# A change to a kernel

A Trainium2 kernel in Tile for eight cores. Each change is traced through the code before it is run; then its result is given, and at the end why.

## The inputs

From the reference program:

~~~python
kernel_name = 'mk_early_fusion_d1_tok_img1024_r4_10bf60'
~~~

The reference program's inputs, by name, type and shape, before any split over the cores:

~~~text
x: bfloat16 [32, 256, 64, 2]
txt: bfloat16 [32, 77, 256]
L0_tok_log_dt: bfloat16 [256]
L0_tok_inv_A_real: bfloat16 [256, 64]
L0_tok_A_imag: bfloat16 [256, 64]
L0_tok_B_ri: bfloat16 [256, 64, 2]
L0_attn_w_attn: bfloat16 [256, 768]
L0_attn_b_attn: bfloat16 [768]
L0_attn_w_proj: bfloat16 [256, 256]
L0_attn_b_proj: bfloat16 [256]
L0_ffn_ln_g: bfloat16 [256]
L0_ffn_ln_b: bfloat16 [256]
L0_ffn_bn_g: bfloat16 [256]
L0_ffn_bn_b: bfloat16 [256]
L0_ffn_bn_mean: bfloat16 [256]
L0_ffn_bn_var: bfloat16 [256]
L0_ffn_Wr: bfloat16 [256, 8]
L0_ffn_br: bfloat16 [8]
L0_ffn_W_down: bfloat16 [8, 256, 64]
L0_ffn_b_down: bfloat16 [8, 64]
L0_ffn_W_up: bfloat16 [8, 64, 256]
L0_ffn_b_up: bfloat16 [8, 256]
~~~

## The kernel

This version passes the check below.

~~~python
from contextlib import ExitStack
import concourse.bass as bass
from concourse import mybir
from concourse.libnrt import PhysicalAddress
from concourse.replica_groups import get_dma_mask_from_physical, logical_to_physical_core_id
ALU = mybir.AluOpType
AF = mybir.ActivationFunctionType
F32 = mybir.dt.float32
BF = mybir.dt.bfloat16
U32 = mybir.dt.uint32
I32 = mybir.dt.int32
ET = mybir.EngineType
PSUM = bass.MemoryType.PSUM
MESH = ("core_a", "core_b", "hbm")
GROUPS = [list(range(8))]
S = 333
SP = 384
NB = 4
CH = [(0, 128), (128, 128), (256, 77)]
PW = 666
LS = 2.0**-28
DMAX = 4e27
RMAX = 4e26
POFF = [0, 333, 538]
EPS = 1e-5
def input_shard_spec():
    return {
        "x": (None, MESH, None, None),
        "txt": (MESH, None, None),
        "L0_tok_log_dt": (MESH,),
        "L0_tok_inv_A_real": (MESH, None),
        "L0_tok_A_imag": (MESH, None),
        "L0_tok_B_ri": (MESH, None, None),
    }
def kernel(tc, ins, outs):
    nc = tc.nc
    V, G, A, T = nc.vector, nc.gpsimd, nc.scalar, nc.tensor
    out = outs[0]
    st = ExitStack()
    cp = st.enter_context(tc.tile_pool(name="const", bufs=1))
    wk = st.enter_context(tc.tile_pool(name="work", bufs=2))
    def ct(name, shape, dt=BF):
        return cp.tile(shape, dt, name=name)
    mm = T.matmul
    A.preload_act_table_set("natural_log_exp_and_others")
    eps1 = ct("eps1", [128, 1], F32)
    V.memset(eps1[:], EPS)
    eps2 = ct("eps2", [128, 1], F32)
    V.memset(eps2[:], EPS * EPS)
    P0 = ct("P0", [32, 257])
    xn = ct("xn", [128, 8, 128])
    xv = ins["x"][:, :, :, :].rearrange("c h n r -> (c h) (n r)").rearrange("(t p) f -> p t f", p=128)
    nc.sync.dma_start(out=P0[:, 0:64], in_=ins["L0_tok_inv_A_real"][:, :])
    nc.scalar.dma_start(out=P0[:, 256:257], in_=ins["L0_tok_log_dt"][:].unsqueeze(1))
    nc.sync.dma_start(out=P0[:, 64:128], in_=ins["L0_tok_A_imag"][:, :])
    nc.scalar.dma_start(out=P0[:, 128:256], in_=ins["L0_tok_B_ri"][:, :, :].rearrange("h n r -> h (n r)"))
    nc.sync.dma_start(out=xn[:, 0:4, :], in_=xv[:, 0:4, :])
    nc.scalar.dma_start(out=xn[:, 4:8, :], in_=xv[:, 4:8, :])
    wa = ct("wa", [128, 2, 768])
    nc.sync.dma_start(out=wa[:], in_=ins["L0_attn_w_attn"][:, :].rearrange("(k p) c -> p k c", p=128))
    txn = ct("txn", [77, NB, 256])
    nc.sync.dma_start(out=txn[:], in_=ins["txt"][:, :, :].rearrange("c s d -> s c d"))
    wp = ct("wp", [128, 2, 256])
    nc.sync.dma_start(out=wp[:], in_=ins["L0_attn_w_proj"][:, :].rearrange("(k p) c -> p k c", p=128))
    wd = ct("wd", [128, 2, 8, 64])
    for k in range(2):
        nc.sync.dma_start(out=wd[:, k], in_=ins["L0_ffn_W_down"][:, k * 128 : (k + 1) * 128, :].rearrange("e p h -> p e h"))
    wu = ct("wu", [65, 8, 256])
    nc.sync.dma_start(out=wu[0:64], in_=ins["L0_ffn_W_up"][:, :, :].rearrange("e h d -> h e d"))
    idf = ct("idf", [128, 128], F32)
    G.memset(idf[:], 1.0)
    G.affine_select(idf[:], idf[:], pattern=[[1, 128]], compare_op=ALU.is_equal, fill=0.0, base=0, channel_multiplier=-1)
    idb = ct("idb", [128, 128])
    G.tensor_copy(idb[:], idf[:])
    vecs = ["L0_attn_b_proj", "L0_ffn_ln_g", "L0_ffn_ln_b", "L0_ffn_bn_g", "L0_ffn_bn_b", "L0_ffn_bn_mean", "L0_ffn_bn_var"]
    vrow = ct("vrow", [20, 128])
    for i, n in enumerate(vecs):
        nc.gpsimd.dma_start(out=vrow[2 * i : 2 * i + 2, :], in_=ins[n][:].rearrange("(k p) -> k p", p=128))
    nc.gpsimd.dma_start(out=vrow[14:20, :], in_=ins["L0_attn_b_attn"][:].rearrange("(k p) -> k p", p=128))
    bdr = ct("bdr", [8, 64])
    nc.gpsimd.dma_start(out=bdr[:], in_=ins["L0_ffn_b_down"][:, :])
    wr = ct("wr", [128, 2, 8])
    nc.gpsimd.dma_start(out=wr[:], in_=ins["L0_ffn_Wr"][:, :].rearrange("(k p) e -> p k e", p=128))
    brb = ct("brb", [128, 8])
    nc.gpsimd.dma_start(out=brb[:], in_=ins["L0_ffn_br"][:].unsqueeze(0).to_broadcast([128, 8]))
    nc.gpsimd.dma_start(out=wu[64:65], in_=ins["L0_ffn_b_up"][:, :].unsqueeze(0))
    o256 = ct("o256", [128, 128])
    G.memset(o256[:], 1.0 / 256)
    cO = ct("cO", [128, 128])
    G.memset(cO[:], -1.0 / 256)
    cI = ct("cI", [128, 128])
    G.tensor_tensor(cI[:], idb[:], cO[:], op=ALU.add)
    o256f = ct("o256f", [128, 128], F32)
    G.memset(o256f[:], 1.0 / 256)
    ones1 = ct("ones1", [128, 1])
    G.memset(ones1[:], 1.0 / 256)
    onesp = ct("onesp", [128, 2, 32])
    G.memset(onesp[:], 0.0)
    G.memset(onesp[:, 0, 0:16], 1.0)
    G.memset(onesp[:, 1, 16:32], 1.0)
    iota8 = ct("iota8", [128, 8], F32)
    G.iota(iota8[:], pattern=[[1, 8]], base=0, channel_multiplier=0, allow_small_or_imprecise_dtypes=True)
    msk = ct("msk", [128, 2], F32)
    mrow = ct("mrow", [128, 8, 16], F32)
    G.memset(mrow[:], 0.0)
    G.memset(mrow[:, 0:8:2, :], 1.0)
    hT = ct("hT", [128, 2, NB, SP])
    G.memset(hT[:, :, :, S:SP], 0.0)
    PT = [ct(f"PT{i}", [128, 2, PW]) for i in range(6)]
    flg = ct("flg", [128, 3, 2 * NB], F32)
    bad = ct("bad", [128, 1], I32)
    xTs, kTs, h2s, hids = [], [], [], []
    for i in range(2):
        xTs.append(ct(f"xT{i}", [128, 2, SP]))
        G.memset(xTs[i][:, :, S:SP], 0.0)
        kTs.append(ct(f"kT{i}", [128, 2, 2, SP]))
        G.memset(kTs[i][:, :, :, S:SP], 0.0)
        h2s.append(ct(f"h2{i}", [128, 2, SP]))
        G.memset(h2s[i][:, :, S:SP], 0.0)
        hids.append(ct(f"hid{i}", [65, SP]))
        G.memset(hids[i][:, S:SP], 0.0)
    send = ct("send", [128, 8, 256])
    recv = ct("recv", [128, 8, 256])
    rgat = [ct(f"rgat{b}", [128, 8, 3, 256]) for b in range(NB)]
    ok = ct("ok", [128, 16], F32)
    G.memset(ok[:], 0.0)
    okall = ct("okall", [128, 8, 16], F32)
    idle = ct("idle", [128, 8, 16], F32)
    was = ct("was", [128, 2, 768])
    vT = ct("vT", [128, 20], F32)
    vTb = ct("vTb", [128, 20])
    bp2 = ct("bp2", [128, 2], F32)
    wds = ct("wds", [128, 2, 8, 65])
    G.memset(wds[:, :, :, 64:65], 0.0)
    gw = ct("gw", [128, 2, 512])
    bd2 = ct("bd2", [65, 8], F32)
    wrf = ct("wrf", [128, 2, 8], F32)
    brf = ct("brf", [128, 8], F32)
    def rsqrt(dst, v, n, tag, bias=None):
        t = wk.tile([128, n], F32, name="ln" + tag)
        if bias is None:
            A.activation(t[:], v, AF.Ln)
        else:
            A.activation(t[:], v, AF.Ln, bias=bias)
        A.activation(dst, t[:], AF.Exp, scale=-0.5)
    with tc.tile_pool(name="psA", bufs=1, space=PSUM) as pa, tc.tile_pool(name="wkA", bufs=1) as wa_pool:
        def at(name, shape, dt=F32):
            return wa_pool.tile(shape, dt, name=name)
        dt_ = at("dt_", [32, 1])
        A.activation(dt_[:], P0[:, 256:257], AF.Exp)
        eA = at("eA", [32, 64])
        A.activation(eA[:], P0[:, 0:64], AF.Exp)
        D = at("D", [32, 4, 64])
        m1 = at("m1", [32, 64])
        b2 = at("b2", [32, 64])
        t0 = at("t0", [32, 64])
        t1 = at("t1", [32, 64])
        V.tensor_scalar(b2[:], P0[:, 64:128], dt_[:], 0.5, op0=ALU.mult, op1=ALU.mult)
        V.tensor_tensor(t1[:], b2[:], b2[:], op=ALU.mult)
        V.tensor_scalar(m1[:], eA[:], dt_[:], 0.5, op0=ALU.mult, op1=ALU.mult)
        V.tensor_scalar(m1[:], m1[:], 1.0, None, op0=ALU.add)
        V.tensor_tensor(t0[:], m1[:], m1[:], op=ALU.mult)
        V.tensor_tensor(t0[:], t0[:], t1[:], op=ALU.add)
        V.reciprocal(t0[:], t0[:])
        V.scalar_tensor_tensor(D[:, 1], b2[:], -2.0, t0[:], op0=ALU.mult, op1=ALU.mult)
        V.tensor_tensor(t1[:], m1[:], t0[:], op=ALU.mult)
        V.tensor_scalar(D[:, 0], t1[:], 2.0, -1.0, op0=ALU.mult, op1=ALU.add)
        V.tensor_copy(D[:, 2:4], P0[:, 128:256].rearrange("p (n r) -> p r n", r=2))
        psD = pa.tile([128, 4, 16], F32, name="psD")
        for k in (2, 3, 0, 1):
            for hh in range(2):
                mm(psD[64 * hh : 64 * hh + 64, k, :], D[:, k, :], idf[0:32, 16 * hh : 16 * hh + 16], start=True, stop=True)
        X = at("X", [128, 3, 17, 16])
        V.memset(X[:, 1, 0, :], 1.0)
        V.memset(X[:, 0, 0, :], 0.0)
        V.memset(X[:, 2, 0, :], 0.0)
        V.tensor_copy(X[:, 1:3, 1, :], psD[:, 0:2, :])
        V.tensor_scalar(X[:, 0, 1, :], psD[:, 1, :], -1.0, None, op0=ALU.mult)
        BB = at("BB", [128, 2, 16])
        V.tensor_scalar(BB[:], psD[:, 2:4, :], 2.0, None, op0=ALU.mult)
        BL = at("BL", [128, 2, 2, 16], BF)
        V.tensor_copy(BL[:, 0], BB[:])
        u0 = at("u0", [128, 2, 16, 16])
        u1 = at("u1", [128, 2, 16, 16])
        def double(Z, base, m):
            a0, a1 = base, base + m
            r = Z[:, 1, a1 - 1, :].unsqueeze(1).unsqueeze(1).to_broadcast([128, 2, m, 16])
            i = Z[:, 2, a1 - 1, :].unsqueeze(1).unsqueeze(1).to_broadcast([128, 2, m, 16])
            V.tensor_tensor(u0[:, :, 0:m, :], Z[:, 1:3, a0:a1, :], r, op=ALU.mult)
            V.tensor_tensor(u1[:, :, 0:m, :], Z[:, 0:2, a0:a1, :], i, op=ALU.mult)
            V.tensor_tensor(Z[:, 1:3, a1 : a1 + m, :], u0[:, :, 0:m, :], u1[:, :, 0:m, :], op=ALU.add)
            V.tensor_scalar(Z[:, 0, a1 : a1 + m, :], Z[:, 2, a1 : a1 + m, :], -1.0, None, op0=ALU.mult)
        for m in (1, 2, 4, 8):
            double(X, 1, m)
        Q = at("Q", [128, 2, 3, 16, 8], BF)
        for g in range(2):
            A.activation(Q[:, g], X[:, :, 0:16, 8 * g : 8 * g + 8], AF.Copy)
        Y = at("Y", [128, 3, 8, 16])
        V.tensor_copy(Y[:, :, 0, :], X[:, :, 16, :])
        for m in (1, 2, 4):
            double(Y, 0, m)
        PB = at("PB", [128, 2, 2, 8, 8], BF)
        for g in range(2):
            V.tensor_copy(PB[:, g], Y[:, 1:3, :, 8 * g : 8 * g + 8])
        VT = [at(f"VT{g}", [128, 2, 8, 128], BF) for g in range(2)]
        tA = [at(f"tA{g}", [128, 7, 32, 8], BF) for g in range(2)]
        tB = [at(f"tB{g}", [128, 7, 32, 8], BF) for g in range(2)]
        def outer(E, g, a0, a1):
            n = a1 - a0
            q12 = Q[:, g, 1:3].rearrange("p r b h -> p (r b) h").unsqueeze(1).to_broadcast([128, n, 32, 8])
            q01 = Q[:, g, 0:2].rearrange("p r b h -> p (r b) h").unsqueeze(1).to_broadcast([128, n, 32, 8])
            pr = PB[:, g, 0, a0 - 1 : a1 - 1, :].unsqueeze(2).to_broadcast([128, n, 32, 8])
            pi = PB[:, g, 1, a0 - 1 : a1 - 1, :].unsqueeze(2).to_broadcast([128, n, 32, 8])
            sl = slice(a0 - 1, a1 - 1)
            E.tensor_tensor(tA[g][:, sl], q12, pr, op=ALU.mult)
            E.tensor_tensor(tB[g][:, sl], q01, pi, op=ALU.mult)
            tv = [t[:, sl].rearrange("p a (r b) h -> p a r (b h)", r=2) for t in (tA[g], tB[g])]
            E.tensor_tensor(VT[g][:, :, a0:a1].rearrange("p r a f -> p a r f"), tv[0], tv[1], op=ALU.add)
        psC = pa.tile([128, 2, 32, 16], F32, name="psC")
        for t in range(8):
            for ri in range(2):
                for hh in range(2):
                    lhs = xn[:, t, :].rearrange("p (n r) -> p r n", r=2)[:, ri, :]
                    rhs = idb[:].rearrange("p (c h) -> p c h", h=32)[:, :, 16 * hh : 16 * hh + 16]
                    mm(psC[64 * hh : 64 * hh + 64, ri, 4 * t : 4 * t + 4, :], lhs, rhs, start=True, stop=True)
        C3 = at("C3", [128, 3, 32, 16], BF)
        A.activation(C3[:, 1:3], psC[:], AF.Copy)
        A.activation(C3[:, 0], psC[:, 1], AF.Copy, scale=-1.0)
        GG = at("GG", [128, 2, 64, 16], BF)
        gA = at("gA", [128, 2, 64, 16], BF)
        gB = at("gB", [128, 2, 64, 16], BF)
        def gmul(E, lt, hs):
            n = hs.stop - hs.start
            br_ = BL[:, lt, 0, hs].unsqueeze(1).to_broadcast([128, 64, n])
            bi_ = BL[:, lt, 1, hs].unsqueeze(1).to_broadcast([128, 64, n])
            E.tensor_tensor(gA[:, lt, :, hs], C3[:, 1:3].rearrange("p r c h -> p (r c) h")[:, :, hs], br_, op=ALU.mult)
            E.tensor_tensor(gB[:, lt, :, hs], C3[:, 0:2].rearrange("p r c h -> p (r c) h")[:, :, hs], bi_, op=ALU.mult)
            E.tensor_tensor(GG[:, lt, :, hs], gA[:, lt, :, hs], gB[:, lt, :, hs], op=ALU.add)
        gmul(G, 0, slice(0, 16))
        w0 = at("w0", [128, 2, 16])
        w1 = at("w1", [128, 2, 16])
        V.tensor_tensor(w0[:], BB[:], Y[:, 1, 7, :].unsqueeze(1).to_broadcast([128, 2, 16]), op=ALU.mult)
        V.tensor_tensor(w1[:], BB[:], Y[:, 2, 7, :].unsqueeze(1).to_broadcast([128, 2, 16]), op=ALU.mult)
        V.tensor_tensor(BL[:, 1, 0], w0[:, 0], w1[:, 1], op=ALU.add)
        V.tensor_tensor(BL[:, 1, 1], w0[:, 1], w1[:, 0], op=ALU.subtract)
        for g in range(2):
            A.activation(VT[g][:, :, 0], Q[:, g, 1:3].rearrange("p r b h -> p r (b h)"), AF.Copy)
        def px(shape, dt=F32):
            return pa.tile(shape, dt, name="px", tag="px")
        psv = px([128, 20])
        mm(psv[:], vrow[:], idb[0:20, 0:20], start=True, stop=True)
        A.activation(vT[:], psv[:], AF.Copy)
        A.activation(vTb[:], psv[:], AF.Copy)
        psm = px([128, 1])
        mm(psm[:], mrow[:].rearrange("p a b -> p (a b)"), o256f[:, 0:1], start=True, stop=True)
        V.tensor_scalar(msk[:, 0:1], psm[:], 2.0, None, op0=ALU.mult)
        V.tensor_scalar(msk[:, 1:2], psm[:], -2.0, 1.0, op0=ALU.mult, op1=ALU.add)
        for k in range(2):
            for n in range(2):
                ps = px([128, 384])
                for kk in range(2):
                    mm(ps[:], (cI if k == kk else cO)[:], wa[:, kk, 384 * n : 384 * n + 384], start=(kk == 0), stop=(kk == 1))
                A.activation(was[:, k, 384 * n : 384 * n + 384], ps[:], AF.Copy)
        psX = px([128, 2, NB, 78], BF)
        for b in range(NB):
            for k in range(2):
                T.transpose(psX[:, k, b, 0:77], txn[:, b, 128 * k : 128 * k + 128], idb[0:77, 0:77])
        A.activation(hT[:, :, :, 256:S], psX[:, :, :, 0:77], AF.Copy)
        for k in range(2):
            A.activation(gw[:, k], wd[:, k].rearrange("p e h -> p (e h)"), AF.Copy, scale=vT[:, 2 + k : 3 + k])
        V1 = [ct(f"V1_{b}", [128, 3, 768]) for b in range(2)]
        for b in range(2):
            A.activation(V1[b][:], vT[:, 0:1].unsqueeze(1).to_broadcast([128, 3, 768]), AF.Copy, scale=0.0)
        outer(V, 0, 1, 8)
        gmul(V, 1, slice(0, 8))
        outer(G, 1, 5, 8)
        outer(V, 1, 1, 5)
        gmul(V, 1, slice(8, 16))
        psK = [[pa.tile([128, 8, 2, 32], F32, name=f"psK{g}{hh}") for hh in range(2)] for g in range(2)]
        for g in range(2):
            for h in range(8):
                for ri in range(2):
                    for hh in range(2):
                        ps = slice(64 * hh, 64 * hh + 64)
                        mm(
                            psK[g][hh][:, h],
                            VT[g][ps, ri].rearrange("p a (b h) -> p h (a b)", h=8)[:, h],
                            GG[ps, :, 32 * ri : 32 * ri + 32, 8 * g + h],
                            start=(ri == 0),
                            stop=(ri == 1),
                        )
            for hh in range(2):
                o = send[:].rearrange("p s f -> p (s f)").rearrange("p (dc l h) -> p dc l h", l=2, h=32)
                o = o[:, :, :, 16 * hh + 8 * g : 16 * hh + 8 * g + 8]
                i = psK[g][hh][:].rearrange("p h l c -> p c l h")
                if hh == 0:
                    A.activation(o, i, AF.Copy)
                else:
                    V.tensor_copy(o, i)
    cc = st.enter_context(tc.collective(replica_groups=GROUPS, shared_outs=[recv[:], okall[:], idle[:]] + [r[:] for r in rgat], sems=3 + 2 * NB))
    inc = cc.remote_dma_broadcast_einops(recv[:], send[:], remote_sem=cc.sems[0], rearrange="R p S f -> S p R f")
    cc.wait_inc(cc.sems[0], inc, acquire=[recv[:]])
    sc = st.enter_context(tc.tile_pool(name="sc", bufs=2, space=PSUM))
    pv = st.enter_context(tc.tile_pool(name="pv", bufs=1, space=PSUM))
    mp = st.enter_context(tc.tile_pool(name="mp", bufs=2, space=PSUM))
    def mtile(shape, dt=F32):
        return mp.tile(shape, dt, name="mt", tag="mt")
    def square(src, tag, eng=V):
        sq = wk.tile([128, 2, SP], BF, name="sq" + tag)
        eng.tensor_tensor(sq[:], src, src, op=ALU.mult)
        return sq
    def stats(pairs, tag, second):
        nb = len(pairs)
        n = 3 * nb
        ps = mtile([128, 2, n])
        for i, (t, q) in enumerate(pairs):
            for j in range(3):
                for w, x in ((0, t), (1, q)):
                    for k in range(2):
                        mm(ps[:, w, 3 * i + j : 3 * i + j + 1], x[:, k, 128 * j : 128 * j + 128], ones1[:], start=(k == 0), stop=(k == 1))
        sm = wk.tile([128, 2, n], F32, name="sm" + tag)
        V.tensor_copy(sm[:], ps[:])
        v = wk.tile([128, n], F32, name="va" + tag)
        V.tensor_tensor(v[:], sm[:, 0], sm[:, 0], op=ALU.mult)
        V.tensor_tensor(v[:], sm[:, 1], v[:], op=ALU.subtract)
        rb = wk.tile([128, n], BF, name="rb" + tag)
        if second:
            V.tensor_scalar(v[:], v[:], 0.0, 1.0 + EPS, op0=ALU.max, op1=ALU.mult)
        else:
            V.tensor_scalar(v[:], v[:], 0.0, None, op0=ALU.max)
        return rb, lambda: rsqrt(rb[:], v[:], n, tag, bias=eps2[:] if second else eps1[:])
    def spread(rb, i):
        R = mtile([128, S])
        for j, (s0, w) in enumerate(CH):
            mm(R[:, s0 : s0 + w], rb[:, 3 * i + j : 3 * i + j + 1].to_broadcast([128, 128]), idb[:, 0:w], start=True, stop=True)
        return R
    def unpack(b):
        V.tensor_copy(
            hT[:, :, b, 0:256].rearrange("p l (r h) -> p l r h", h=32),
            recv[:].rearrange("p r (c l h) -> p c l r h", c=NB, l=2)[:, b],
        )
    qTs = {}
    rbs = {}
    prepared = []
    def late_prep():
        for k in range(2):
            ps = mtile([128, 512])
            for kk in range(2):
                mm(ps[:], (cI if k == kk else cO)[:], gw[:, kk], start=(kk == 0), stop=(kk == 1))
            A.activation(wds[:, k, :, 0:64], ps[:].rearrange("p (e h) -> p e h", h=64), AF.Copy)
        yield 2
        psb = mtile([128, 2])
        for m in range(2):
            for k in range(2):
                mm(psb[:, m : m + 1], wp[:, k, 128 * m : 128 * m + 128], vTb[:, 18 + k : 19 + k], start=(k == 0), stop=(k == 1))
        V.tensor_tensor(bp2[:], psb[:], vT[:, 0:2], op=ALU.add)
        yield 2
        psbd = mtile([64, 8])
        mm(psbd[:], bdr[:], idb[0:8, 0:8], start=True, stop=False, skip_group_check=True)
        for e in range(8):
            for k in range(2):
                mm(psbd[:, e : e + 1], wd[:, k, e, :], vTb[:, 4 + k : 5 + k], start=False, stop=(e == 7 and k == 1), skip_group_check=True)
        V.memset(bd2[64:65, :], 1.0)
        V.tensor_copy(bd2[0:64, :], psbd[:])
        yield 2
        bns = wk.tile([128, 2], F32, name="bns")
        V.tensor_scalar(bns[:], vT[:, 12:14], EPS, None, op0=ALU.add)
        rsqrt(bns[:], bns[:], 2, "bn")
        V.tensor_tensor(bns[:], bns[:], vT[:, 6:8], op=ALU.mult)
        yield 2
        cv = wk.tile([128, 2], F32, name="cv")
        V.tensor_tensor(cv[:], vT[:, 4:6], vT[:, 10:12], op=ALU.subtract)
        V.tensor_tensor(cv[:], cv[:], bns[:], op=ALU.mult)
        V.tensor_tensor(cv[:], cv[:], vT[:, 8:10], op=ALU.add)
        yield 2
        gbn = wk.tile([128, 2], F32, name="gbn")
        V.tensor_tensor(gbn[:], bns[:], vT[:, 2:4], op=ALU.mult)
        wr32 = wk.tile([128, 2, 8], F32, name="wr32")
        V.tensor_copy(wr32[:], wr[:])
        gwr = wk.tile([128, 2, 8], F32, name="gwr")
        for k in range(2):
            V.tensor_scalar(gwr[:, k], wr32[:, k], gbn[:, k : k + 1], None, op0=ALU.mult)
        yield 2
        psr = mtile([128, 16])
        for k in range(2):
            mm(psr[:, 0:8], o256f[:], gwr[:, k], start=(k == 0), stop=(k == 1))
        for k in range(2):
            V.tensor_tensor(wrf[:, k], gwr[:, k], psr[:, 0:8], op=ALU.subtract)
        V.tensor_scalar(wrf[:], wrf[:], 1.0 / S, None, op0=ALU.mult)
        yield 2
        psr2 = mtile([128, 8])
        for k in range(2):
            mm(psr2[:], cv[:, k : k + 1].to_broadcast([128, 128]), wr32[:, k], start=(k == 0), stop=(k == 1))
        V.tensor_tensor(brf[:], psr2[:], brb[:], op=ALU.add)
        yield 2
        prepared.append(True)
    def stats_rest():
        sqs = []
        for b in range(1, NB):
            sqs.append((hT[:, :, b, :], square(hT[:, :, b, :], str(b), G)[:]))
            yield 1
        yield 2
        rb, root = stats(sqs, "r", False)
        root()
        yield 4
        for b in range(1, NB):
            rbs[b] = (rb, b - 1)
    def pre(b):
        h = hT[:, :, b, :]
        xT, kT, v1 = xTs[b % 2], kTs[b % 2], V1[b % 2]
        R = spread(*rbs[b])
        V.tensor_tensor(xT[:, :, 0:S], h[:, :, 0:S], R[:].unsqueeze(1).to_broadcast([128, 2, S]), op=ALU.mult)
        qT = wk.tile([128, 2, S], BF, name="qT")
        kf = wk.tile([128, 2, S], BF, name="kf")
        qTs[b] = qT
        yield 3
        for m in (0, 2, 1, 3):
            ps = mtile([128, S])
            for k in range(2):
                mm(ps[:], was[:, k, 128 * m : 128 * m + 128], xT[:, k, 0:S], start=(k == 0), stop=(k == 1))
            bias = vT[:, 14 + m : 15 + m]
            if m < 2:
                V.tensor_scalar(qT[:, m], ps[:], bias, None, op0=ALU.add)
            else:
                V.tensor_scalar(kf[:, m - 2], ps[:], bias, None, op0=ALU.add)
                for par in range(2):
                    V.tensor_scalar(kT[:, m - 2, par, 0:S], kf[:, m - 2], msk[:, par : par + 1], None, op0=ALU.mult)
            yield 1
        for j in range(3):
            ps = mtile([128, 256])
            for k in range(2):
                mm(ps[:], xT[:, k, 128 * j : 128 * j + 128], was[:, k, 512:768], start=(k == 0), stop=(k == 1))
            V.tensor_copy(
                v1[:, j].rearrange("p (g t c) -> p g t c", t=2, c=48)[:, :, :, 0:16],
                ps[:].rearrange("p (g t d) -> p g t d", t=2, d=16),
            )
            yield 1
    def pt(b, u):
        return PT[(8 * b + u) % 6]
    def operands(b, u):
        half = u // 4
        qT, kT = qTs[b], kTs[b % 2]
        hp = (0, 4, 1, 5)[u % 4]
        ops = []
        for hd in (hp, hp + 2):
            rs = slice(32 * (hd // 2), 32 * (hd // 2) + 32)
            ops.append((kT[rs, half, hd % 2, :], qT[rs, half, :], (32 * (hd // 2), 0)))
        return ops
    sss = {}
    def scores(t):
        b, u, part = t // 16, t % 16 // 2, t % 2
        ops = operands(b, u)
        ss = sss[t] = sc.tile([128, 2, 512], F32, name="ss", tag="sc")
        if part == 0:
            for i, (kk, qq, tp) in enumerate(ops):
                mm(ss[:, i, 0:S], kk[:, 0:128], qq, start=True, stop=True, tile_position=tp)
            return
        for i, (kk, qq, tp) in enumerate(ops):
            mm(ss[:, i, 0:205], kk[:, 128:256], qq[:, 128:S], start=True, stop=True, tile_position=tp)
        for i, (kk, qq, tp) in enumerate(ops):
            mm(ss[:, i, 205:282], kk[:, 256:384], qq[:, 256:S], start=True, stop=True, tile_position=tp)
    def exps(t):
        b, u, part = t // 16, t % 16 // 2, t % 2
        P, ss = pt(b, u), sss.pop(t)
        if part == 0:
            A.activation(P[:, :, 0:S], ss[:, :, 0:S], AF.Exp, scale=0.25)
            return
        A.activation(P[:, :, S : S + 282], ss[:, :, 0:282], AF.Exp, scale=0.25)
        blk = P[:].rearrange("p i (c w) -> p i c w", c=2)[:, :, :, 0:128]
        G.affine_select(blk, blk, pattern=[[0, 2], [0, 2], [1, 128]], compare_op=ALU.is_ge, fill=0.0, base=0, channel_multiplier=-1)
        blk = P[0:77, :, 538:615]
        G.affine_select(blk, blk, pattern=[[0, 2], [1, 77]], compare_op=ALU.is_ge, fill=0.0, base=0, channel_multiplier=-1)
    pvs = {}
    order = [0]
    aTs = {}
    def weigh(b, half, par, chunks):
        v1 = V1[b % 2]
        for c in chunks:
            s0, w = CH[c]
            for nd in "ND":
                for g in range(4):
                    P = pt(b, 4 * half + 2 * par + g // 2)[0:w, g % 2, POFF[c] : POFF[c] + S - s0]
                    o = 96 * (4 * half + g) + 32 * par
                    mm(
                        pvs[nd][32 * g : 32 * g + 32, s0:S],
                        v1[0:w, c, o : o + 32] if nd == "N" else onesp[0:w, par],
                        P,
                        start=(par == 0 and c == 0),
                        stop=(par == 1 and c == 2),
                        tile_position=(0, 32 * g),
                        skip_group_check=True,
                    )
    def close(b, half, par):
        yield 3
        i = 2 * b + half
        while order[0] < 2 * i + par:
            yield -1
        if par == 0:
            pvs["N"] = pv.tile([128, S], F32, name="pvN")
            pvs["D"] = pv.tile([128, S], F32, name="pvD")
        weigh(b, half, par, (0, 1, 2))
        if par == 0:
            order[0] += 1
            return
        if half == 0:
            aTs[b] = wk.tile([128, 2, S], BF, name="aT")
        ln_ = wk.tile([128, S], F32, name="lnD")
        V.tensor_scalar(ln_[:], pvs["D"][:], DMAX, None, op0=ALU.min, op1=ALU.max, accum_out=flg[:, 0, i : i + 1])
        yield 4
        A.activation(ln_[:], ln_[:], AF.Ln, scale=LS)
        rec = wk.tile([128, S], F32, name="rec")
        A.activation(rec[:], ln_[:], AF.Exp, scale=-1.0, accum_out=flg[:, 1, i : i + 1])
        yield 2
        V.scalar_tensor_tensor(
            aTs[b][:, half], pvs["N"][:], LS, rec[:], op0=ALU.mult, op1=ALU.mult, accum_out=flg[:, 2, i : i + 1]
        )
        order[0] += 1
        if half == 1:
            add(finish(b), 1 if b == NB - 1 else 2)
            if b == NB - 1:
                add(share_flags(), 2)
    def share_flags():
        yield 3
        good = wk.tile([128, 3, 2 * NB], F32, name="good")
        V.tensor_tensor(good[:, 2], flg[:, 2], flg[:, 2], op=ALU.mult)
        V.tensor_scalar(good[:, 0], flg[:, 0], 0.9 * DMAX, None, op0=ALU.is_lt)
        V.tensor_scalar(good[:, 1], flg[:, 1], RMAX, None, op0=ALU.is_lt)
        V.tensor_scalar(good[:, 2], good[:, 2], 1e37, None, op0=ALU.is_lt)
        gsum = wk.tile([128, 1], F32, name="gsum")
        V.tensor_reduce(gsum[:], good[:], axis=mybir.AxisListType.XY, op=ALU.add)
        yield 3
        ps = mtile([128, 1])
        mm(ps[:], o256f[:], gsum[:], start=True, stop=True)
        V.tensor_copy(ok[:, 0:1], ps[:])
        inc = cc.remote_dma_broadcast_einops(okall[:], ok[:], remote_sem=cc.sems[1 + 2 * NB], repeat="R p f -> S p R f")
        cc.wait_inc(cc.sems[1 + 2 * NB], inc, acquire=[okall[:]])
        yield 8
        tot = wk.tile([128, 1], F32, name="tot")
        V.tensor_reduce(tot[:], okall[:].rearrange("p r f -> p (r f)"), axis=mybir.AxisListType.X, op=ALU.add)
        V.tensor_scalar(bad[:], tot[:], 8.0 * 6 * NB * 128 / 256 - 0.25, None, op0=ALU.is_lt)
    def attend(b):
        qT, kT, v1 = qTs[b], kTs[b % 2], V1[b % 2]
        aT = aTs[b] = wk.tile([128, 2, S], BF, name="aT")
        for half in range(2):
            pn = pv.tile([128, S], F32, name="pvN")
            for hd in range(8):
                g, par = hd // 2, hd % 2
                rs = slice(32 * g, 32 * g + 32)
                for j, (s0, w) in enumerate(CH):
                    ps = mtile([128, S])
                    mm(ps[0:w, :], qT[rs, half, s0 : s0 + w], kT[rs, half, par, 0:S], start=True, stop=True, tile_position=(32 * g, 0))
                    sx = wk.tile([128, S], F32, name="lnD")
                    V.tensor_copy(sx[0:w], ps[0:w])
                    G.affine_select(sx[0:w], sx[0:w], pattern=[[-1, S]], compare_op=ALU.is_ge, fill=-40000.0, base=s0, channel_multiplier=1)
                    mx = wk.tile([128, 1], F32, name="nm")
                    V.tensor_reduce(mx[0:w], sx[0:w], axis=mybir.AxisListType.X, op=ALU.max)
                    V.tensor_scalar(mx[0:w], mx[0:w], -0.25, None, op0=ALU.mult)
                    den = wk.tile([128, 1], F32, name="gs")
                    pr = wk.tile([128, S], F32, name="rec")
                    A.activation(pr[0:w], sx[0:w], AF.Exp, scale=0.25, bias=mx[0:w], accum_out=den[0:w])
                    V.reciprocal(den[0:w], den[0:w])
                    pb = wk.tile([128, 2, S], BF, name="kf")
                    V.tensor_scalar(pb[0:w, 0], pr[0:w], den[0:w], None, op0=ALU.mult)
                    for c, (t0_, kw) in enumerate(CH):
                        pt_ = mtile([128, 128], BF)
                        T.transpose(pt_[0:kw, 0:w], pb[0:w, 0, t0_ : t0_ + kw], idb[0:w, 0:w])
                        V.tensor_copy(PT[c][0:kw, 0, s0 : s0 + w], pt_[0:kw, 0:w])
                for c, (_, kw) in enumerate(CH):
                    o = 96 * (4 * half + g) + 32 * par
                    mm(
                        pn[32 * g : 32 * g + 32, :],
                        v1[0:kw, c, o : o + 32],
                        PT[c][0:kw, 0, 0:S],
                        start=(par == 0 and c == 0),
                        stop=(par == 1 and c == 2),
                        tile_position=(0, 32 * g),
                        skip_group_check=True,
                    )
            V.tensor_copy(aT[:, half], pn[:])
    def finish(b):
        yield 3
        while not prepared:
            yield -1
        yield from ffn(b, rgat)
        yield 2
        gather(b, rgat, 1)
    def ffn(b, bufs):
        h, h2, hid, aT = hT[:, :, b, :], h2s[b % 2], hids[b % 2], aTs[b]
        for m in range(2):
            ps = mtile([128, S])
            for k in range(2):
                mm(ps[:], wp[:, k, 128 * m : 128 * m + 128], aT[:, k, :], start=(k == 0), stop=(k == 1))
            V.scalar_tensor_tensor(h2[:, m, 0:S], ps[:], bp2[:, m : m + 1], h[:, m, 0:S], op0=ALU.add, op1=ALU.add)
            yield 1
        sq = square(h2[:], "2")
        yield 2
        rb, root = stats([(h2[:], sq[:])], "2", True)
        yield 4
        root()
        yield 3
        R2 = spread(rb, 0)
        hr = wk.tile([128, 2, S], BF, name="hr")
        xs = wk.tile([128, 2], F32, name="xs")
        for k in range(2):
            V.scalar_tensor_tensor(hr[:, k], h2[:, k, 0:S], 1.0, R2[:], op0=ALU.mult, op1=ALU.mult, accum_out=xs[:, k : k + 1])
        yield 3
        psl = mtile([128, 8])
        for k in range(2):
            mm(psl[:], xs[:, k : k + 1].to_broadcast([128, 128]), wrf[:, k], start=(k == 0), stop=(k == 1))
        lg = wk.tile([128, 8], F32, name="lg")
        V.tensor_tensor(lg[:], psl[:], brf[:], op=ALU.add)
        mx = wk.tile([128, 8], F32, name="mx")
        ix = wk.tile([128, 8], U32, name="ix")
        V.max(mx[:], lg[:])
        V.max_index(ix[:], mx[:], lg[:])
        nm = wk.tile([128, 1], F32, name="nm")
        V.tensor_scalar(nm[:], mx[:, 0:1], -1.0, None, op0=ALU.mult)
        ixf = wk.tile([128, 1], F32, name="ixf")
        V.tensor_copy(ixf[:], ix[:, 0:1])
        yield 4
        ex = wk.tile([128, 8], F32, name="ex")
        gs = wk.tile([128, 1], F32, name="gs")
        A.activation(ex[:], lg[:], AF.Exp, bias=nm[:], accum_out=gs[:])
        yield 1
        gate = wk.tile([128, 1], F32, name="gate")
        V.reciprocal(gate[:], gs[:])
        oh = wk.tile([65, 8], F32, name="oh")
        V.tensor_scalar(oh[:], iota8[0:65, :], ixf[0:65, :], gate[0:65, :], op0=ALU.is_equal, op1=ALU.mult)
        gb = wk.tile([65, 1], F32, name="gb")
        ohx = wk.tile([65, 8], F32, name="ohx")
        V.scalar_tensor_tensor(ohx[:], oh[:], 1.0, bd2[:], op0=ALU.mult, op1=ALU.mult, accum_out=gb[:])
        e_ = nc.values_load(ix[0:1, 0:1], engines=[ET.PE], min_val=0, max_val=7)
        psh = mtile([65, S])
        wdf = wds[:].rearrange("p k e h -> p k (e h)")
        for k in range(2):
            mm(psh[:], wdf[:, k, bass.ds(e_ * 65, 65)], hr[:, k, :], start=(k == 0), stop=(k == 1))
        yield 1
        A.activation(hid[:, 0:S], psh[:], AF.Relu, bias=gb[:], scale=gate[0:65, :])
        yield 2
        wuf = wu[:].rearrange("p e d -> p (e d)")
        for j in range(3):
            pso = mtile([128, 256])
            js = slice(128 * j, 128 * j + 128)
            for k in range(2):
                mm(pso[:, 128 * k : 128 * k + 128], h2[:, k, js], idb[:], start=(k == 0), stop=False, skip_group_check=True)
            mm(pso[:], hid[:, js], wuf[:, bass.ds(e_ * 256, 256)], start=False, stop=True, skip_group_check=True)
            V.tensor_copy(bufs[b][:, 0, j], pso[:])
            yield 1
    def gather(b, bufs, first):
        sem = cc.sems[first + b]
        g = bufs[b]
        for arm in tc.SwitchCoreId([ET.Pool, ET.SP]):
            rank = arm.logical % 8
            base = arm.logical - rank
            tgt = logical_to_physical_core_id(base, arm.node_id_4)
            tp = PhysicalAddress.from_phys(tgt, node_id=arm.node_id_4)
            if rank != 0:
                mask = get_dma_mask_from_physical(arm.pa.phys, tgt)
                cc.remote_dma(
                    g[:, rank].rearrange("p j d -> p (j d)"),
                    g[:, 0].rearrange("p j d -> p (j d)"),
                    remote_sem=sem,
                    pid=tp.pnc,
                    routing_id=tp.rid,
                    dma_engine_mask=mask,
                )
            else:
                tot = 0
                for r in range(1, 8):
                    src = logical_to_physical_core_id(base + r, arm.node_id_4)
                    tot += bin(get_dma_mask_from_physical(src, tgt)).count("1")
                cc.wait_inc(sem, tot, acquire=[g[:, 1:8]])
                ov = out[:, :, :].rearrange("(r c) s d -> c s r d", c=NB)[b]
                for j, (s0, w) in enumerate(CH):
                    nc.sync.dma_start(out=ov[s0 : s0 + w], in_=g[0:w, :, j, :])
    for b in range(NB):
        unpack(b)
    slot = 0
    fill = []
    def add(g, prio=0):
        fill.append([slot + next(g), g, prio])
    def step(g):
        d = next(g[1], None)
        if d is None:
            fill.remove(g)
        else:
            g[0] = slot + abs(d)
        return d is None or d > 0
    def advance(limit=99):
        for g in sorted(fill, key=lambda g: g[2]):
            if g[0] <= slot and limit:
                limit -= step(g)
    def pre_next(b):
        while b not in rbs:
            yield -1
        yield from pre(b)
    nxt = [None] * (NB + 1)
    with tc.manual_schedule(engines={ET.PE}):
        warm = pv.tile([128, 512], F32, name="pvN")
        def busy(n):
            for _ in range(n):
                mm(warm[:], o256[:], wa[:, 0, 0:512], start=True, stop=True)
        busy(8)
        rb0, root = stats([(hT[:, :, 0, :], square(hT[:, :, 0, :], "0")[:])], "0", False)
        root()
        rbs[0] = (rb0, 0)
        nxt[0] = [0, pre(0), -1]
        fill.append(nxt[0])
        busy(4)
        for n in (2, 1, 0):
            step(nxt[0])
            busy(n)
        scores(0)
        scores(1)
        exps(0)
        exps(1)
        for _ in stats_rest():
            pass
        add(late_prep(), 3)
        for v in range(8 * NB):
            b, u = v // 8, v % 8
            if u == 7 and b + 1 < NB:
                while nxt[b + 1] in fill:
                    slot += 1
                    advance()
            if v:
                exps(2 * v)
                exps(2 * v + 1)
            if v + 1 < 8 * NB:
                scores(2 * v + 2)
                scores(2 * v + 3)
            if u % 2 == 1:
                add(close(b, u // 4, (u % 4) // 2))
            if u == (1 if b else 0) and b + 1 < NB:
                nxt[b + 1] = [slot, pre_next(b + 1), 1]
                fill.append(nxt[b + 1])
            advance(2)
            slot += 1
            advance(2)
            slot += 1
        while fill:
            advance()
            slot += 1
    redo = nc.values_load(bad[0:1, 0:1], min_val=0, max_val=1)
    with tc.If(redo != 0):
        for b in range(NB):
            for j in range(3):
                V.memset(rgat[b][0:1, 1, j, 0:1], 0.0)
                V.tensor_copy(ok[0:1, 1 + 3 * b + j : 2 + 3 * b + j], rgat[b][0:1, 1, j, 0:1])
        inc = cc.remote_dma_broadcast_einops(idle[:], ok[:], remote_sem=cc.sems[2 + 2 * NB], repeat="R p f -> S p R f")
        cc.wait_inc(cc.sems[2 + 2 * NB], inc, acquire=[idle[:]])
        zero = wk.tile([1, 1], F32, name="zero")
        V.tensor_scalar(zero[:], idle[0:1, 7, 1:2], 0.0, None, op0=ALU.mult)
        f0, root = stats([(hT[:, :, 0, :], square(hT[:, :, 0, :], "0")[:])], "0", False)
        root()
        f1, root = stats([(hT[:, :, b, :], square(hT[:, :, b, :], str(b))[:]) for b in range(1, NB)], "r", False)
        root()
        for b in range(NB):
            rbs[b] = (f1, b - 1) if b else (f0, 0)
            for _ in pre(b):
                pass
            attend(b)
            for _ in ffn(b, rgat):
                pass
            V.tensor_tensor(rgat[b][0:1, 0, 0, 0:1], rgat[b][0:1, 0, 0, 0:1], zero[:], op=ALU.add)
            gather(b, rgat, 1 + NB)
    st.close()
~~~

## The check

Each version is built for the chip and then run in the instruction-level simulator with its race detector on. The run must end, and the outputs must be finite and agree with the reference within bounds. A version can fail by a data race, a semaphore race, a deadlock, NaN or inf, wrong values, a read of memory that it has not written, or a refusal by the build. The simulator fills memory that was never written with NaN and refuses most reads of bytes that still belong to an earlier tile. Tile gives a tile its slot at its first write; tiles of one tag take their slots in the order in which the code first writes them, while other ready work may be reordered; a deadlock over slots is found when the kernel is built.

## Change 1, to the kernel above

~~~diff
--- before.py
+++ after.py
@@ -459,6 +459,9 @@
             mm(ss[:, i, 0:205], kk[:, 128:256], qq[:, 128:S], start=True, stop=True, tile_position=tp)
         for i, (kk, qq, tp) in enumerate(ops):
             mm(ss[:, i, 205:282], kk[:, 256:384], qq[:, 256:S], start=True, stop=True, tile_position=tp)
+    def stir(n):
+        for _ in range(n):
+            mm(pvs["D"][:, 336:512], o256[:], was[:, 0, 0:176], start=True, stop=True, skip_group_check=True)
     def exps(t):
         b, u, part = t // 16, t % 16 // 2, t % 2
         P, ss = pt(b, u), sss.pop(t)
@@ -497,7 +500,7 @@
             yield -1
         if par == 0:
             pvs["N"] = pv.tile([128, S], F32, name="pvN")
-            pvs["D"] = pv.tile([128, S], F32, name="pvD")
+            pvs["D"] = pv.tile([128, 512], F32, name="pvD")
         weigh(b, half, par, (0, 1, 2))
         if par == 0:
             order[0] += 1
@@ -505,7 +508,7 @@
         if half == 0:
             aTs[b] = wk.tile([128, 2, S], BF, name="aT")
         ln_ = wk.tile([128, S], F32, name="lnD")
-        V.tensor_scalar(ln_[:], pvs["D"][:], DMAX, None, op0=ALU.min, op1=ALU.max, accum_out=flg[:, 0, i : i + 1])
+        V.tensor_scalar(ln_[:], pvs["D"][:, 0:S], DMAX, None, op0=ALU.min, op1=ALU.max, accum_out=flg[:, 0, i : i + 1])
         yield 4
         A.activation(ln_[:], ln_[:], AF.Ln, scale=LS)
         rec = wk.tile([128, S], F32, name="rec")
@@ -696,7 +699,7 @@
         yield from pre(b)
     nxt = [None] * (NB + 1)
     with tc.manual_schedule(engines={ET.PE}):
-        warm = pv.tile([128, 512], F32, name="pvN")
+        warm = pvs["D"] = pv.tile([128, 512], F32, name="pvD")
         def busy(n):
             for _ in range(n):
                 mm(warm[:], o256[:], wa[:, 0, 0:512], start=True, stop=True)
@@ -728,6 +731,7 @@
                 exps(2 * v + 1)
             if v + 1 < 8 * NB:
                 scores(2 * v + 2)
+                stir(4 if b == 0 else 3)
                 scores(2 * v + 3)
             if u % 2 == 1:
                 add(close(b, u // 4, (u % 4) // 2))
~~~

### Trace

1. The hunks, in order.
 - `stir(n)` is new: n matmuls into `pvs["D"][:, 336:512]`, stationary `o256`, moving `was[:, 0, 0:176]`, all with `start=True`.
 - The `pvD` tile in `close` widens from `[128, S]` to `[128, 512]`.
 - The DVE read of D is cut to `[:, 0:S]`.
 - `warm` moves from tag `pvN` to tag `pvD` and becomes the first `pvs["D"]`.
 - The main loop calls `stir` between `scores(2v+2)` and `scores(2v+3)`, 4 times for b=0, else 3.

2. Shapes and space. 512 fp32 are 2048 bytes, one bank, and a `[128, 333]` tile is padded to a bank already. Banks: `sc` 2x2, `pv` 2x1, `mp` 2x1, total 8, as before. The stir output has 512-336 = 176 columns, matching `0:176` of `was`. K and M are both 128. Legal.

3. Who writes the operands before the first stir? `was` is filled by `A.activation(was[:, k, ...])` in the psA block and `o256` by a memset. `pvs["D"]` exists because `warm` assigns it before v=0. No unwritten read arises.

4. Slot order of tag `pvD`. Does the first `close` tile deadlock behind `warm`? `warm` is last touched by the stir at v=2, which is ahead of the first `close` weigh in PE order, so its release precedes the new tile's first write. `pvN` now simply begins in `close`. Closed.

5. Race of stir with the DVE read. After par 1, `V.tensor_scalar(ln_[:], pvs["D"][:, 0:S], ...)` reads D, and later stirs write the same bank. Tile tracks same-bank accesses within one tensor and serializes PE behind the DVE read; no cycle, since every dependency points backwards in code order. Closed.

6. When do the weighs run? At v=1 (u=1, slot 2) `add(close(0,0,0))` yields 3, so it is due at slot 5. The advances of v=2 use slots 4 and 5, so par 0 weighs in the second advance of v=2. `close(0,0,1)` is added at v=3, slot 6, due at slot 9, the second advance of v=4. Priority 0 sorts it ahead of the fillers with priorities 1 to 3.

7. Which stirs lie between? Those of v=3 and v=4: eight matmuls into the open D tile, in fixed PE order under `manual_schedule`. Middle trip, b=1: u=1 is v=9, slot 18, due 21 (v=10); par 1 is added at v=11, due 25 (v=12); the stirs of v=11 and v=12, six matmuls, lie between. Last, b=3 half 1: u=5 is v=29, due slot 61 (v=30). That par 0 weigh follows the last stir, at v=30, because `v + 1 < 8 * NB` fails at v=31. That group alone may survive.

8. Do disjoint columns protect D? Columns 336:512 do not touch 0:333. However, the Trainium skill, on PSUM, states that a first_mm matmul clears the written-bits over the whole 2 KiB bank for every quadrant it writes, keeping the data. The stir writes 128 partitions, so all four quadrants are cleared. `skip_group_check=True` affects only the simulator's check.

9. Effect on par 1. Its matmuls have `start=(par == 0 and c == 0)`, false. Chunk c=0 covers `s0:S` = 0:333, finds bits clear and overwrites. The stationary is `onesp[0:w, 1]`, with ones only in columns 16:32, so rows 0:16 of each quadrant receive exactly 0. Chunks 1 and 2 add zeros there. The par 0 denominators are lost. N is untouched, since the stir addresses only D.

10. Downstream. `op0=ALU.min` with DMAX keeps 0. `AF.Ln` of 0 gives -inf, then `AF.Exp, scale=-1.0` of -inf gives +inf in `rec`. `aTs` becomes N*LS*inf: inf, or NaN where N is 0. The projection matmuls then mix inf into `h2`, and the stats and router turn it to NaN.

11. Does the fallback rescue it? `flg[:, 1]` sums `rec` to inf, `is_lt RMAX` fails and `bad` becomes 1, so `redo` recomputes through `attend`, which uses no D. That could restore final outputs. Yet the inf and NaN have already appeared in `rec`, `aT` and `h2` on the way, and `ix` from NaN logits feeds `values_load` with `max_val=7` before any redo.

12. Weighing. The cleared bits are certain on every schedule, because PE order is fixed; the first meeting is the zero denominator of b=0, half 0, giving inf from Ln and Exp. A bad expert index comes later, and a rescue by `redo` is the remaining chance of a pass. The forecast is inf or NaN on the way.

Verdict before the run: it produces NaN or inf (chance of passing: 6 in 100).

### Result

The version produced NaN or inf.

~~~text
concourse.bass_interp.WorkerFailure: Worker process crashed during simulation: 1 (exit code 1), 2 (exit code 1), 3 (exit code 1), 4 (exit code 1), 5 (exit code 1), 6 (exit code 1), 7 (exit code 1), 8 (exit code 1)
Worker 1 raised bass_rust.NonfiniteError: dt.float32@lnD_836_set:[[333, 128], [1, 333]]_acted has 21312 nonfinite elements, 50%
(The other workers' errors are in this exception's `raised`, and on stderr.)
~~~

## Trying a fix

Steps 8 to 10 found this fault. The message's `lnD` tile, marked `acted`, is the Ln output; its 21312 nonfinite elements are 64 rows times 333 columns, the rows 0:16 of four quadrants that step 9 leaves at zero. The `start=True` in `stir` must go.

~~~diff
--- before.py
+++ after.py
@@ -462,5 +462,5 @@
     def stir(n):
         for _ in range(n):
-            mm(pvs["D"][:, 336:512], o256[:], was[:, 0, 0:176], start=True, stop=True, skip_group_check=True)
+            mm(pvs["D"][:, 336:512], o256[:], was[:, 0, 0:176], start=False, stop=True, skip_group_check=True)
     def exps(t):
         b, u, part = t // 16, t % 16 // 2, t % 2
~~~

With `start=False` no stir clears written-bits, so par 1 adds to the par 0 sums. The first stir on each new D tile finds clear bits and overwrites columns 336:512, as the k=1 matmul into `pso` does; `warm` was written in full. Later stirs only accumulate small finite values that nobody reads. Banks stay at eight. The remaining risk is a check on adding after a closed group, which `skip_group_check=True` should cover. Chance of passing: 91 in 100.

The patched version passed the check.

The run bears the cause out: only `start` of the `stir` matmul changed, and the check passes, though the patched version was not run on a chip. The patch cures the fault; every stir stays, no order is added and nothing is given up. One detail of the forecast is false: "The first stir on each new D tile". The last D tile, of b=3 half 1, is first written after the last stir and gets none.

## Why change 1 failed

The Trainium skill's PSUM page gives the rule that decides the case: a matmul with `first_mm` clears the written-bits, and a matmul without it overwrites where a bit is clear and adds where it is set. Before the change, nothing wrote to the D bank between its par 0 and par 1 weighs, so the bits set by par 0 held.

By that page silicon clears the bits too, so the fast path would lose these denominators. However, if Ln of 0 is -inf there as in the simulator, `flg[:, 1]` would then fail `RMAX`, and `redo` recomputes through `attend`, without D (not run).
On a chip, neither a wrong nor a right final output is shown by the printed code; the checker objects by stopping at the -inf.

The trace in hindsight. Steps 8 and 9 decided it, and step 10's -inf from Ln is where the run stopped. The verdict named the right failure.

Recounted and sound: 8 banks, 176 columns, eight stirs at v=3 and v=4.

Step 11 is false for this run: "the inf and NaN have already appeared in `rec`, `aT` and `h2`". The run stopped at `lnD`, before `rec` was written. Its NaN index in `values_load` is a guess, not run.

Step 7 is false in its middle trip, because it skips `while order[0] < 2 * i + par`: the par 0 weigh of b=1, half 0, due at slot 21, is held until the half before it closes at slot 23, the second advance of v=11. Only the three stirs of v=12 then lie between it and par 1, not six. The last par 0 weigh is likewise held from slot 61 to slot 63 (v=31), still after the last stir, so that conclusion stands.

The patched version settles steps 4 and 5: the moved `warm` tile and the stir beside the DVE read pass the check there.

To carry over. When a matmul is added into spare columns of a PSUM bank that holds an open accumulation group, check its start flag: with it set, the written-bits of the whole bank are cleared in each quadrant written, however disjoint the columns.
